# A change to a kernel

A Trainium2 kernel in Tile for eight cores. Each change is traced through the code before it is run; then its result is given, and at the end why.

## The inputs

From the reference program:

~~~python
kernel_name = 'mk_adj_preln_d2_adj_r2_9d2d4d'
~~~

The reference program's inputs, by name, type and shape, before any split over the cores:

~~~text
x: bfloat16 [8192, 128]
adj: bfloat16 [8192, 8192]
L0_gnn_W: bfloat16 [128, 128]
L0_gnn_b: bfloat16 [128]
L1_gnn_w_par: bfloat16 [256]
L1_gnn_b_par: bfloat16 [1]
L1_gnn_w_chi: bfloat16 [256]
L1_gnn_b_chi: bfloat16 [1]
~~~

## The kernel

This version passes the check below.

~~~python
import math
from contextlib import ExitStack
import concourse.bass as bass
from concourse import mybir
from concourse.masks import make_identity
from concourse.replica_groups import get_cc_xor_peer_info
BF = mybir.dt.bfloat16
F32 = mybir.dt.float32
I32 = mybir.dt.int32
AF = mybir.ActivationFunctionType
OP = mybir.AluOpType
ET = mybir.EngineType
GROUPS = [list(range(8))]
def input_shard_spec():
    return {}
def kernel(tc, ins, outs):
    nc = tc.nc
    adj, x = ins["adj"], ins["x"]
    out = outs[0]
    V, A, T_, G, S = nc.vector, nc.scalar, nc.tensor, nc.gpsimd, nc.sync
    with ExitStack() as top:
        ent = top.enter_context
        ent(tc.manual_schedule(engines={ET.PE, ET.Activation, ET.DVE, ET.SP}))
        cst = ent(tc.sbuf_pool(name="cst", bufs=1))
        bigp = ent(tc.sbuf_pool(name="big", bufs=1))
        dram = ent(tc.tile_pool(name="dram", bufs=1, space=bass.MemoryType.DRAM))
        pid = S.partition_id()
        AT = bigp.tile([128, 4, 32, 256], I32, name="AT")
        ATb = AT[:].bitcast(BF)
        t_dram = dram.tile([8, 128, 528], I32, name="t_dram")
        o_dram = dram.tile([8, 128, 1024], BF, name="o_dram")
        stN, stA = ExitStack(), ExitStack()
        natp = stN.enter_context(tc.sbuf_pool(name="nat", bufs=4, side="left"))
        pa = stA.enter_context(tc.sbuf_pool(name="pa", bufs=1, side="right"))
        ps = ent(tc.psum_pool(name="ps", bufs=1, reuse_waits="tile"))
        h_all = pa.tile([128, 8, 8, 128], BF, name="h_all")
        dis_all = [pa.tile([16, 128], F32, name=f"dis_all{m}") for m in range(4)]
        c = ent(
            tc.collective(
                replica_groups=GROUPS,
                shared_outs=[h_all[:]] + [d[:] for d in dis_all] + [t_dram[:], o_dram[:]],
                sems=8,
            )
        )
        nat = {}
        def load(n):
            k, pq = divmod(n, 4)
            T = nat[n] = natp.tile([128, 4096], BF, name="T")
            rows = adj[bass.ds(pid * 1024 + (pq * 256 + k * 64), 64), :]
            for p in range(4):
                S.dma_start(
                    out=T[32 * p : 32 * p + 32, :].rearrange("b (g c) -> b g c", c=256),
                    in_=rows.rearrange("(b h) (r p c) -> p b (h r) c", h=2, r=8, p=4)[p],
                )
        apid = A.partition_id()
        xb = cst.tile([128, 8, 128], BF, name="xb")
        xov = x[bass.ds(apid * 1024, 1024), :].rearrange("(p m a e) f -> p a m (e f)", p=4, m=4, a=32, e=2)
        for p in range(4):
            A.dma_start(out=xb[32 * p : 32 * p + 32].rearrange("a (m e) f -> a m (e f)", m=4), in_=xov[p])
        w_nat = cst.tile([128, 128], BF, name="w_nat")
        wsc = cst.tile([128, 4], BF, name="wsc")
        brow = cst.tile([1, 132], BF, name="brow")
        def load_weights():
            G.dma_start(out=w_nat[:], in_=ins["L0_gnn_W"][:, :])
            G.dma_start(out=wsc[:, 0:2], in_=ins["L1_gnn_w_par"][:].rearrange("(h f) -> f h", h=2))
            G.dma_start(out=wsc[:, 2:4], in_=ins["L1_gnn_w_chi"][:].rearrange("(h f) -> f h", h=2))
            G.dma_start(out=brow[:, 0:128], in_=ins["L0_gnn_b"][:].unsqueeze(0))
            G.dma_start(out=brow[:, 128:129], in_=ins["L1_gnn_b_par"][:].unsqueeze(0))
            G.dma_start(out=brow[:, 129:130], in_=ins["L1_gnn_b_chi"][:].unsqueeze(0))
        ident_f = cst.tile([128, 128], F32, name="ident_f")
        make_identity(nc, ident_f[:])
        ident_b = cst.tile([128, 128], BF, name="ident_b")
        V.tensor_copy(out=ident_b[:], in_=ident_f[:])
        sel = cst.tile([128, 32], F32, name="sel")
        V.reduce_sum(out=sel[:], in_=ident_f[:].rearrange("q (p b) -> q b p", p=4), axis=mybir.AxisListType.X)
        ones_row = cst.tile([1, 128], BF, name="ones_row")
        V.memset(ones_row[:], 1.0)
        ones_b = cst.tile([128, 1], BF, name="ones_b")
        V.memset(ones_b[:], 1.0)
        tiny = cst.tile([128, 1], F32, name="tiny")
        V.memset(tiny[:], 2.0**-63)
        ep5 = cst.tile([128, 1], F32, name="ep5")
        V.memset(ep5[:], 1e-5)
        x1 = cst.tile([128, 8, 128], F32, name="x1")
        wT = cst.tile([128, 128], BF, name="wT")
        bias_bc = cst.tile([128, 130], F32, name="bias_bc")
        dis_own = cst.tile([128, 8], F32, name="dis_own")
        hT = cst.tile([128, 1024], BF, name="hT")
        wrep = cst.tile([128, 2, 128], BF, name="wrep")
        t_src = cst.tile([128, 528], I32, name="t_src")
        t_own = t_src[:, 0:512].bitcast(BF).rearrange("q (t f) -> q t f", t=8)
        sr_own = t_src[:, 512:528].bitcast(F32).rearrange("q (t c) -> q t c", t=8)
        tT = cst.tile([128, 1024], BF, name="tT")
        h_own = pa.tile([128, 8, 128], BF, name="h_own")
        rs = pa.tile([128, 32], F32, name="rs")
        acc = ps.tile([128, 1024], F32, name="acc", tag="acc")
        for h in range(2):
            V.memset(acc[:, h * 512 : h * 512 + 512], 0.0)
        def trans(n):
            V.transpose(
                out=AT[:, n // 4, :, n % 4 * 64 : n % 4 * 64 + 64].rearrange("q m (b h) -> q h m b", h=2),
                in_=nat[n][:].bitcast(I32).rearrange("q (h m a) -> q h m a", h=2, a=32),
            )
        def rowsum(n, hh, on_dve):
            tin = nat[n][:, hh * 2048 : (hh + 1) * 2048]
            col = rs[:, 2 * n + hh : 2 * n + hh + 1]
            if on_dve:
                jv = natp.tile([128, 2048], BF, name="jv", bufs=1)
                V.tensor_scalar(out=jv[:], in0=tin, scalar1=1.0, scalar2=0.0, op0=OP.mult, op1=OP.add, accum_out=col)
            else:
                ja = natp.tile([128, 2048], BF, name="ja", bufs=1)
                A.activation(out=ja[:], in_=tin, func=AF.Copy, accum_out=col)
        def l0_mm(r, m, e, lo, hi):
            rhs = ATb[:, :, r * 4 + m, :].rearrange("q k (i e) -> q k i e", e=2)
            if hi - lo <= 256:
                rhs = rhs[:, lo // 256, lo % 256 : lo % 256 + hi - lo, e]
            else:
                rhs = rhs[:, lo // 256 : hi // 256, :, e]
            T_.matmul(
                acc[:, lo:hi], lhsT=h_all[:, r, m * 2 + e, :], rhs=rhs,
                start=False, stop=False, skip_group_check=True,
            )
        prs, exs = {}, {}
        drow = [pa.tile([2, 128], F32, name=f"drow{k}") for k in range(4)]
        def chain_pe(k):
            pr = prs[k] = ps.tile([2, 128], F32, name="pr", tag="s0")
            for pq in range(4):
                T_.matmul(
                    pr[:, 32 * pq : 32 * pq + 32], lhsT=rs[:, k * 8 + pq * 2 : k * 8 + pq * 2 + 2], rhs=sel[:],
                    start=True, stop=True,
                )
        def chain_act(k):
            ex = exs[k] = pa.tile([2, 128], F32, name="ex", bufs=2)
            A.activation(out=ex[:], in_=prs[k][:], func=AF.Ln, bias=tiny[0:2, :])
            A.activation(out=ex[:], in_=ex[:], func=AF.Exp, scale=-0.5)
        def chain_out(k):
            V.scalar_tensor_tensor(
                out=drow[k][:], in0=prs[k][:], scalar=0.0, in1=exs[k][:], op0=OP.is_gt, op1=OP.mult
            )
            inc = c.remote_dma_broadcast_einops(
                dis_all[k][:], drow[k][:], remote_sem=c.sems[k], repeat="R p f -> S (R p) f"
            )
            c.wait_inc(c.sems[k], inc, acquire=[dis_all[k][:]])
        def chain_c(k):
            pd = ps.tile([128, 8, 2], F32, name="pd", tag="s1")
            T_.matmul(
                pd[:].rearrange("q r e -> q (r e)"), lhsT=dis_all[k][:], rhs=ident_f[0:16, 0:16], start=True, stop=True
            )
            if k == 3:
                for r in range(8):
                    for e in range(2):
                        hv = h_all[:, r, k * 2 + e, :]
                        V.tensor_scalar_mul(out=hv, in0=hv, scalar1=pd[:, r, e : e + 1])
                return
            dcol = pa.tile([128, 8, 2], F32, name="dcol", bufs=2)
            V.tensor_copy(out=dcol[:], in_=pd[:])
            nv = (2, 2, 4)[k]
            for r in range(nv):
                for e in range(2):
                    hv = h_all[:, r, k * 2 + e, :]
                    V.tensor_scalar_mul(out=hv, in0=hv, scalar1=dcol[:, r, e : e + 1])
            hv = h_all[:, nv:8, k * 2 : k * 2 + 2, :]
            G.tensor_tensor(
                out=hv, in0=hv, in1=dcol[:, nv:8, :].unsqueeze(3).to_broadcast([128, 8 - nv, 2, 128]), op=OP.mult
            )
        def xpart(k, lo, hi):
            for m in range(k):
                for r in range(8):
                    for e in range(2):
                        l0_mm(r, m, e, lo, hi)
        def ypart(k, rr=range(8), halves=(0, 1)):
            top_ = (k + 1) * 256
            for h2 in halves[: k // 2 + 1]:
                for r in rr:
                    for e in range(2):
                        l0_mm(r, k, e, h2 * 512, min(top_, h2 * 512 + 512))
        def ln_stats(src, pool, ts, mv, tag):
            st = pool.tile([128, len(ts), 6], F32, name=tag)
            for i, t in enumerate(ts):
                V.bn_stats(out=st[:, i, :], in_=src[:, t, :])
            for i, t in enumerate(ts):
                V.bn_aggr(out=mv[:, t, :], in_=st[:, i, :])
        def start_h():
            mv = pa.tile([128, 8, 2], F32, name="l0mv")
            ln_stats(xb, pa, range(8), mv, "l0st")
            rstd = pa.tile([128, 8], F32, name="l0rstd")
            A.activation(out=rstd[:], in_=mv[:, :, 1], func=AF.Ln, bias=ep5[:])
            A.activation(out=rstd[:], in_=rstd[:], func=AF.Exp, scale=-0.5)
            for t in range(8):
                V.tensor_scalar(
                    out=h_own[:, t, :], in0=xb[:, t, :], scalar1=mv[:, t, 0:1], scalar2=rstd[:, t : t + 1],
                    op0=OP.subtract, op1=OP.mult,
                )
            V.tensor_scalar_max(out=h_own[:], in0=h_own[:], scalar1=0.0)
            inc = c.remote_dma_broadcast_einops(
                h_all[:].rearrange("p r t f -> p r (t f)"), h_own[:].rearrange("p t f -> p (t f)"),
                remote_sem=c.sems[4], repeat="R p f -> S p R f",
            )
            c.wait_inc(c.sems[4], inc, acquire=[h_all[:]])
        def prep_weights():
            p0 = ps.tile([128, 128], BF, name="p0", tag="zB")
            T_.transpose(p0[:], w_nat[:], ident_b[:])
            V.tensor_copy(out=wT[:], in_=p0[:])
            p1 = ps.tile([128, 130], F32, name="p1", tag="zB")
            T_.matmul(p1[:], lhsT=ones_row[:], rhs=brow[:, 0:130], start=True, stop=True)
            V.tensor_copy(out=bias_bc[:], in_=p1[:])
            for c2 in range(2):
                V.tensor_copy(out=wrep[:, c2, :], in_=wsc[:, 2 * c2 : 2 * c2 + 1].to_broadcast([128, 128]))
            for t in range(8):
                G.tensor_tensor(out=x1[:, t, :], in0=xb[:, t, :], in1=bias_bc[:, 0:128], op=OP.add)
        A.preload_act_table_set("natural_log_exp_and_others")
        start_h()
        for n in range(16):
            k, i = divmod(n, 4)
            load(n)
            if i == 3:
                rowsum(n, 0, False)
                rowsum(n, 1, True)
                chain_pe(k)
                chain_act(k)
                trans(n)
                chain_out(k)
            else:
                trans(n)
                rowsum(n, 0, False)
                rowsum(n, 1, n % 2 == 1)
            if n == 1:
                load_weights()
            if n == 4:
                prep_weights()
            if i == 0 and k > 0:
                xpart(k - 1, (k - 1) * 256, k * 256)
            if i == 1 and k > 0:
                chain_c(k - 1)
                if k < 3:
                    ypart(k - 1)
                else:
                    xpart(3, 768, 896)
                    ypart(2, range(0, 5))
        ypart(2, range(5, 8))
        xpart(3, 896, 1024)
        pdo = ps.tile([128, 8], F32, name="pdo", tag="zB")
        for k in range(4):
            T_.matmul(
                pdo[:, 2 * k : 2 * k + 2], lhsT=drow[k][:], rhs=ident_f[0:2, 0:2], start=True, stop=True
            )
        V.tensor_copy(out=dis_own[:], in_=pdo[:])
        chain_c(3)
        stN.close()
        bp = ent(tc.sbuf_pool(name="bt", bufs=6, side="left", reuse_waits="tile"))
        bts = {}
        def load_b(g):
            s, m = divmod(g, 4)
            rk = (pid + s) % 8
            Bt = bts[g] = bp.tile([128, 2, 1024], BF, name="Bt")
            if g == 0:
                V.memset(Bt[0:1, 0, 0:1], 0.0)
            bsrc = adj[bass.ds(rk * 1024, 1024), bass.ds(pid * 1024, 1024)].rearrange(
                "(p m a e) c -> m p a e c", p=4, m=4, a=32, e=2
            )[m]
            for p in range(4):
                S.dma_start(out=Bt[32 * p : 32 * p + 32], in_=bsrc[p])
        pz = ps.tile([128, 8, 128], F32, name="pz", tag="zA")
        hTv = hT[:].rearrange("f (m q e) -> f m e q", m=4, e=2)
        mv = pa.tile([128, 8, 2], F32, name="l1mv")
        u = bp.tile([128, 8, 128], F32, name="u", bufs=1)
        ss = pa.tile([128, 8], F32, name="ss")
        def x1_half(h):
            ts = range(4 * h, 4 * h + 4)
            for t in ts:
                T_.matmul(pz[:, t, :], lhsT=hTv[:, t // 2, t % 2, :], rhs=wT[:], start=True, stop=True)
            for t in ts:
                V.scalar_tensor_tensor(
                    out=x1[:, t, :], in0=pz[:, t, :], scalar=dis_own[:, t : t + 1], in1=x1[:, t, :],
                    op0=OP.mult, op1=OP.add,
                )
            ln_stats(x1, pa, ts, mv, f"l1st{h}")
            for t in ts:
                V.tensor_scalar(
                    out=u[:, t, :], in0=x1[:, t, :], scalar1=mv[:, t, 0:1], scalar2=0.0,
                    op0=OP.subtract, op1=OP.max,
                )
        def squares(h):
            for t in range(4 * h, 4 * h + 4):
                sq = bp.tile([128, 128], F32, name="sq", bufs=2)
                A.activation(out=sq[:], in_=u[:, t, :], func=AF.Square, accum_out=ss[:, t : t + 1])
        ypart(3, halves=(0,))
        A.copy(out=hT[:, 0:512], in_=acc[:, 0:512])
        ypart(3, range(0, 4), (1,))
        x1_half(0)
        ypart(3, range(4, 8), (1,))
        for g in range(6):
            load_b(g)
        A.copy(out=hT[:, 512:1024], in_=acc[:, 512:1024])
        squares(0)
        x1_half(1)
        squares(1)
        def small(name, n=8):
            return pa.tile([128, n], F32, name=name)
        lnv, lns, rstd, d, nrm, rn, xc, co = (
            small(s) for s in ("lnv", "lns", "rstd1", "dd", "nrm", "rn", "xc", "co")
        )
        u12, l12, d12 = (small(s, 16) for s in ("u12", "l12", "d12"))
        A.activation(out=lnv[:], in_=mv[:, :, 1], func=AF.Ln, bias=ep5[:])
        A.activation(out=rstd[:], in_=lnv[:], func=AF.Exp, scale=-0.5)
        A.activation(out=lns[:], in_=ss[:], func=AF.Ln, bias=tiny[:])
        V.tensor_tensor(out=d[:], in0=lns[:], in1=lnv[:], op=OP.subtract)
        A.activation(out=nrm[:], in_=d[:], func=AF.Exp, scale=0.5)
        A.activation(out=rn[:], in_=d[:], func=AF.Exp, scale=-0.5)
        V.tensor_scalar(out=xc[:], in0=nrm[:], scalar1=1e-15, scalar2=1.0 - 1e-7, op0=OP.max, op1=OP.min)
        V.tensor_scalar_add(out=u12[:, 0:8], in0=xc[:], scalar1=1.0)
        V.tensor_scalar(out=u12[:, 8:16], in0=xc[:], scalar1=-1.0, scalar2=1.0, op0=OP.mult, op1=OP.add)
        A.activation(out=l12[:], in_=u12[:], func=AF.Ln)
        A.preload_act_table_set("sigmoid_and_others")
        V.tensor_scalar(out=d12[:, 0:8], in0=u12[:, 0:8], scalar1=-1.0, scalar2=1e-30, op0=OP.add, op1=OP.max)
        V.tensor_scalar(out=d12[:, 8:16], in0=u12[:, 8:16], scalar1=-1.0, scalar2=-1e-30, op0=OP.add, op1=OP.min)
        V.reciprocal(out=d12[:], in_=d12[:])
        V.scalar_tensor_tensor(out=rn[:], in0=rn[:], scalar=1e15, in1=rstd[:], op0=OP.min, op1=OP.mult)
        V.scalar_tensor_tensor(out=rn[:], in0=rn[:], scalar=0.5, in1=xc[:], op0=OP.mult, op1=OP.mult)
        V.tensor_tensor(out=l12[:], in0=l12[:], in1=d12[:], op=OP.mult)
        V.tensor_tensor(out=co[:], in0=l12[:, 0:8], in1=l12[:, 8:16], op=OP.add)
        V.scalar_tensor_tensor(out=co[:], in0=co[:], scalar=2.0, in1=rn[:], op0=OP.max, op1=OP.mult)
        for t in range(8):
            if t % 5 in (1, 3):
                A.activation(out=t_own[:, t, :], in_=u[:, t, :], func=AF.Copy, scale=co[:, t : t + 1])
            else:
                V.tensor_scalar_mul(out=t_own[:, t, :], in0=u[:, t, :], scalar1=co[:, t : t + 1])
        pts = [ps.tile([128, 512], BF, name=f"pt{h}", tag=("s1", "zB")[h]) for h in range(2)]
        psr = ps.tile([128, 8, 2], F32, name="psr", tag="s0")
        a_par = ps.tile([128, 1024], F32, name="a_par", tag="acc")
        a_chi = ps.tile([128, 1024], F32, name="a_chi", tag="zA")
        for h in range(2):
            for t in range(4 * h, 4 * h + 4):
                T_.transpose(pts[h][:, (t % 4) * 128 : (t % 4) * 128 + 128], t_own[:, t, :], ident_b[:])
        V.tensor_copy(out=tT[:, 0:512], in_=pts[0][:])
        A.copy(out=tT[:, 512:1024], in_=pts[1][:])
        for h in range(2):
            for t in range(4 * h, 4 * h + 4):
                T_.matmul(
                    psr[:, t, :], lhsT=tT[:, t * 128 : (t + 1) * 128], rhs=wsc[:, 1:4:2], start=True, stop=True
                )
            for m in range(2 * h, 2 * h + 2):
                T_.matmul(
                    a_par[:, m * 256 : (m + 1) * 256].rearrange("x (q e) -> x e q", e=2),
                    lhsT=wrep[:, 0, :], rhs=tT[:, m * 256 : (m + 1) * 256].rearrange("f (e q) -> f e q", e=2),
                    start=True, stop=True,
                )
        for c2 in range(2):
            V.tensor_scalar(
                out=sr_own[:, :, c2], in0=psr[:, :, c2], scalar1=bias_bc[:, 128 + c2 : 129 + c2],
                scalar2=None, op0=OP.add,
            )
        trow = tT[:].rearrange("f (m e p a) -> f p m a e", m=4, e=2, p=4)
        for p in range(4):
            T_.matmul(
                a_chi[:, p * 256 : (p + 1) * 256], lhsT=wrep[:, 1, :], rhs=trow[:, p], start=True, stop=True
            )
        inc = c.remote_dma_broadcast_einops(t_dram[:], t_src[:], remote_sem=c.sems[5], repeat="R p f -> S R p f")
        c.wait_inc(c.sems[5], inc, acquire=[t_dram[:]])
        stA.close()
        with (
            tc.sbuf_pool(name="pc", bufs=2, side="right", reuse_waits="tile") as pc,
        ):
            sup = [ps.tile([128, 512], F32, name=f"sup{h}", tag=f"s{h}") for h in range(2)]
            pidv = V.partition_id()
            tls = {}
            def chi_mm(ts_, m, e, Sc, last):
                scv = Sc[:, e, :].rearrange("q (p k w) -> q k p w", p=4, k=4)
                for h in range(2):
                    T_.matmul(
                        sup[h][:], lhsT=ts_[:, m * 2 + e, :], rhs=scv[:, 2 * h : 2 * h + 2], start=False, stop=last
                    )
            def load_t(s):
                tl = tls[s] = pc.tile([128, 528], I32, name="tl", bufs=3)
                S.dma_start(out=tl[:], in_=t_dram[bass.ds((pid + s) % 8, 1)].squeeze(0))
            for s in range(8):
                if s == 0:
                    ts_, srs = t_own, sr_own
                else:
                    tl = tls[s]
                    ts_ = tl[:, 0:512].bitcast(BF).rearrange("q (t f) -> q t f", t=8)
                    srs = tl[:, 512:528].bitcast(F32).rearrange("q (t c) -> q t c", t=8)
                rv = ((pidv + s) % 8) * 4
                for m in range(4):
                    if 4 * s + m >= 6:
                        load_b(4 * s + m)
                    Bt = bts[4 * s + m]
                    if m == 3 and s < 7:
                        load_t(s + 1)
                    Sp = pc.tile([128, 1024, 2], BF, name="Sp", bufs=3)
                    Sc = pc.tile([128, 2, 1024], BF, name="Sc", bufs=3)
                    for e in range(2):
                        A.activation(out=Sp[:, :, e], in_=a_par[:], func=AF.Sigmoid, bias=srs[:, m * 2 + e, 0:1])
                    for e in range(2):
                        A.activation(out=Sc[:, e, :], in_=a_chi[:], func=AF.Sigmoid, bias=srs[:, m * 2 + e, 1:2])
                    spv = Sp[:].rearrange("q (k i) e -> q k (i e)", k=4)
                    V.tensor_tensor(
                        out=spv, in0=spv, in1=ATb[:, :, bass.ds(rv + m, 1), :].squeeze(2), op=OP.mult
                    )
                    final = s == 7 and m == 3
                    if final:
                        for e in range(2):
                            V.tensor_tensor(out=Sc[:, e, :], in0=Sc[:, e, :], in1=Bt[:, e, :], op=OP.mult)
                    else:
                        V.tensor_tensor(out=Sc[:], in0=Sc[:], in1=Bt[:], op=OP.mult)
                    for e in range(2):
                        first = s == 0 and m == 0 and e == 0
                        for h in range(2):
                            T_.matmul(
                                sup[h][:], lhsT=ts_[:, m * 2 + e, :], rhs=Sp[:, h * 512 : (h + 1) * 512, e],
                                start=first, stop=False,
                            )
                        if not final:
                            chi_mm(ts_, m, e, Sc, False)
                    if final:
                        for e in range(2):
                            chi_mm(ts_, m, e, Sc, e == 1)
            A.preload_act_table_set("natural_log_exp_and_others")
            supT = pc.tile([128, 1024], BF, name="supT", tag="Sp", bufs=3)
            sqT = pc.tile([128, 1024], BF, name="sqT", tag="Sp", bufs=3)
            for h in range(2):
                A.activation(out=sqT[:, h * 512 : h * 512 + 512], in_=sup[h][:], func=AF.Square)
                V.tensor_copy(out=supT[:, h * 512 : h * 512 + 512], in_=sup[h][:])
            pq = ps.tile([128, 8], F32, name="pq", tag="zB")
            pns = [ps.tile([128, 4, 128], BF, name=f"pn{h}", tag=("acc", "zA")[h]) for h in range(2)]
            sv = supT[:].rearrange("f (m q e) -> f m e q", m=4, e=2)
            sqv = sqT[:].rearrange("f (m q e) -> f m e q", m=4, e=2)
            ssq = pc.tile([128, 8], F32, name="ssq", bufs=1)
            for t in range(8):
                T_.matmul(pq[:, t : t + 1], lhsT=sqv[:, t // 2, t % 2, :], rhs=ones_b[:], start=True, stop=True)
            for t in range(8):
                T_.transpose(pns[t // 4][:, t % 4, :], sv[:, t // 2, t % 2, :], ident_b[:])
            def small_d(name):
                return pc.tile([128, 8], F32, name=name, bufs=1)
            lc, n1, e2, rn2, th = (small_d(s) for s in ("lc", "n1", "e2", "rn2", "th"))
            V.tensor_scalar_max(out=ssq[:], in0=pq[:], scalar1=2.0**-63)
            A.activation(out=ssq[:], in_=ssq[:], func=AF.Ln)
            V.tensor_scalar_min(out=lc[:], in0=ssq[:], scalar1=2.0 * math.log(20.0))
            A.activation(out=n1[:], in_=lc[:], func=AF.Exp, scale=0.5)
            A.activation(out=e2[:], in_=n1[:], func=AF.Exp, scale=2.0)
            A.activation(out=rn2[:], in_=ssq[:], func=AF.Exp, scale=-0.5)
            V.tensor_scalar_add(out=th[:], in0=e2[:], scalar1=1.0)
            V.reciprocal(out=th[:], in_=th[:])
            V.scalar_tensor_tensor(out=th[:], in0=e2[:], scalar=-1.0, in1=th[:], op0=OP.add, op1=OP.mult)
            V.scalar_tensor_tensor(
                out=th[:], in0=th[:], scalar=1.0 - 1e-5, in1=rn2[:], op0=OP.min, op1=OP.mult
            )
            ob = pc.tile([128, 8, 128], BF, name="ob", tag="Sc", bufs=3)
            for t in (6, 7, 0, 1, 2, 3, 4, 5):
                src = pns[t // 4][:, t % 4, :]
                if t > 5:
                    tm = pc.tile([128, 128], F32, name="tm", bufs=2)
                    A.activation(out=tm[:], in_=src, func=AF.Copy, scale=th[:, t : t + 1])
                    G.tensor_tensor(out=ob[:, t, :], in0=tm[:], in1=x1[:, t, :], op=OP.add)
                else:
                    V.scalar_tensor_tensor(
                        out=ob[:, t, :], in0=src, scalar=th[:, t : t + 1], in1=x1[:, t, :], op0=OP.mult, op1=OP.add
                    )
            ov = out[:, :].rearrange("(rp m a e) f -> m rp a (e f)", rp=32, m=4, a=32, e=2)
            oo = out[0:1024, :].rearrange("(p m a e) f -> p a m (e f)", p=4, m=4, a=32, e=2)
            iv = o_dram[:].rearrange("r (p a) (m g) -> m (r p) a g", p=4, m=4)
            obf = ob[:].rearrange("q t f -> q (t f)")
            for arm in tc.SwitchCoreId(engines=[ET.Pool, ET.SP, ET.Activation], n=128):
                r = arm.logical % 8
                base = arm.logical - r
                if r == 0:
                    for h in range(2):
                        for p in range(4):
                            src = obf[32 * p : 32 * p + 32, h * 512 : h * 512 + 512]
                            eng = S if p % 2 == 0 else A
                            eng.dma_start(
                                out=oo[p, :, 2 * h : 2 * h + 2], in_=src.rearrange("a (m g) -> a m g", m=2)
                            )
                    for h in range(2):
                        tot = sum(
                            get_cc_xor_peer_info(base + q, q).peer_dma_mask.bit_count() for q in range(1, 8)
                        )
                        c.wait_inc(c.sems[6 + h], tot, acquire=[o_dram[:, :, h * 512 : h * 512 + 512]])
                        for m in range(2 * h, 2 * h + 2):
                            eng = S if m % 2 == 0 else A
                            eng.dma_start(out=ov[m, 4:], in_=iv[m, 4:])
                else:
                    to = get_cc_xor_peer_info(arm.logical, r)
                    for h in range(2):
                        c.remote_dma(
                            o_dram[r, :, h * 512 : h * 512 + 512], obf[:, h * 512 : h * 512 + 512],
                            remote_sem=c.sems[6 + h], pid=to.peer_pid, routing_id=to.peer_routing_id,
                            dma_engine_mask=to.peer_dma_mask,
                        )
~~~

## The check

Each version is built for the chip and then run in the instruction-level simulator with its race detector on. The run must end, and the outputs must be finite and agree with the reference within bounds. A version can fail by a data race, a semaphore race, a deadlock, NaN or inf, wrong values, a read of memory that it has not written, or a refusal by the build. The simulator fills memory that was never written with NaN and refuses most reads of bytes that still belong to an earlier tile. Tile gives a tile its slot at its first write; tiles of one tag take their slots in the order in which the code first writes them, while other ready work may be reordered; a deadlock over slots is found when the kernel is built. The race detector takes semaphore waits and drains, with what follows from them, as order. Queue order serves between TensorE's matmuls and transposes, except in the row-tile case below; on another engine it does not order a compute instruction's write after an earlier compute instruction's read, whatever the distance. It also counts as data races, when nothing orders them, two engines on one PSUM bank and 32-partition quadrant, reads included; two matmuls from different row tiles of one tiling mode into one bank and quadrant; and two Pool instructions in which different Q7 cores both read or both write the same 16 partitions, the cores being counted from each operand's start partition. A wait on an engine's compute instruction covers its earlier compute instructions. Most reads of SBUF or PSUM bytes last written under another tensor's name are refused, padding included.

## Change 1, to the kernel above

~~~diff
--- before.py
+++ after.py
@@ -34,11 +34,12 @@
         pa = stA.enter_context(tc.sbuf_pool(name="pa", bufs=1, side="right"))
         ps = ent(tc.psum_pool(name="ps", bufs=1, reuse_waits="tile"))
         h_all = pa.tile([128, 8, 8, 128], BF, name="h_all")
-        dis_all = [pa.tile([16, 128], F32, name=f"dis_all{m}") for m in range(4)]
+        dis_t = pa.tile([128, 256], F32, name="dis_t")
+        dis_all = [dis_t[32 * k : 32 * k + 8, :] for k in range(4)]
         c = ent(
             tc.collective(
                 replica_groups=GROUPS,
-                shared_outs=[h_all[:]] + [d[:] for d in dis_all] + [t_dram[:], o_dram[:]],
+                shared_outs=[h_all[:]] + [dis_t[:], t_dram[:], o_dram[:]],
                 sems=8,
             )
         )
@@ -121,47 +122,65 @@
                 start=False, stop=False, skip_group_check=True,
             )
         prs, exs = {}, {}
-        drow = [pa.tile([2, 128], F32, name=f"drow{k}") for k in range(4)]
+        drow_t = pa.tile([128, 256], F32, name="drow_t")
+        drow = [drow_t[32 * k : 32 * k + 1, :] for k in range(4)]
+        def pe_rowsum(n):
+            k, i = divmod(n, 4)
+            if i == 0:
+                prs[k] = ps.tile([1, 512], F32, name="pr", tag="s0")
+            for rm in range(32):
+                T_.matmul(
+                    prs[k][:, i * 128 : i * 128 + 128], lhsT=ones_b[:], rhs=ATb[:, k, rm, i * 128 : i * 128 + 128],
+                    start=rm == 0, stop=rm == 31,
+                )
         def chain_pe(k):
-            pr = prs[k] = ps.tile([2, 128], F32, name="pr", tag="s0")
+            pr = prs[k] = ps.tile([1, 256], F32, name="pr", tag="s0")
+            prv = pr[:].rearrange("o (q e) -> o q e", e=2)
             for pq in range(4):
-                T_.matmul(
-                    pr[:, 32 * pq : 32 * pq + 32], lhsT=rs[:, k * 8 + pq * 2 : k * 8 + pq * 2 + 2], rhs=sel[:],
-                    start=True, stop=True,
-                )
+                for e in range(2):
+                    c0 = k * 8 + pq * 2 + e
+                    T_.matmul(
+                        prv[:, 32 * pq : 32 * pq + 32, e], lhsT=rs[:, c0 : c0 + 1], rhs=sel[:], start=True, stop=True
+                    )
         def chain_act(k):
-            ex = exs[k] = pa.tile([2, 128], F32, name="ex", bufs=2)
-            A.activation(out=ex[:], in_=prs[k][:], func=AF.Ln, bias=tiny[0:2, :])
+            if k < 2:
+                deg = pa.tile([1, 256], F32, name="deg", bufs=1)
+                V.reduce_sum(
+                    out=deg[:], in_=prs[k][:].rearrange("o (c e) -> o c e", e=2), axis=mybir.AxisListType.X
+                )
+                prs[k] = deg
+            ex = exs[k] = pa.tile([1, 256], F32, name="ex", bufs=1)
+            A.activation(out=ex[:], in_=prs[k][:], func=AF.Ln, bias=tiny[0:1, :])
             A.activation(out=ex[:], in_=ex[:], func=AF.Exp, scale=-0.5)
         def chain_out(k):
             V.scalar_tensor_tensor(
-                out=drow[k][:], in0=prs[k][:], scalar=0.0, in1=exs[k][:], op0=OP.is_gt, op1=OP.mult
+                out=drow[k], in0=prs[k][:], scalar=0.0, in1=exs[k][:], op0=OP.is_gt, op1=OP.mult
             )
             inc = c.remote_dma_broadcast_einops(
-                dis_all[k][:], drow[k][:], remote_sem=c.sems[k], repeat="R p f -> S (R p) f"
-            )
-            c.wait_inc(c.sems[k], inc, acquire=[dis_all[k][:]])
+                dis_all[k], drow[k], remote_sem=c.sems[k], repeat="R p f -> S (R p) f"
+            )
+            c.wait_inc(c.sems[k], inc, acquire=[dis_all[k]])
         def chain_c(k):
-            pd = ps.tile([128, 8, 2], F32, name="pd", tag="s1")
-            T_.matmul(
-                pd[:].rearrange("q r e -> q (r e)"), lhsT=dis_all[k][:], rhs=ident_f[0:16, 0:16], start=True, stop=True
-            )
+            pd = ps.tile([128, 2, 8], F32, name="pd", tag="s1")
+            dv = dis_all[k].rearrange("r (q e) -> r e q", e=2)
+            for e in range(2):
+                T_.matmul(pd[:, e, :], lhsT=dv[:, e, :], rhs=ident_f[32 * k : 32 * k + 8, 32 * k : 32 * k + 8], start=True, stop=True)
             if k == 3:
                 for r in range(8):
                     for e in range(2):
                         hv = h_all[:, r, k * 2 + e, :]
-                        V.tensor_scalar_mul(out=hv, in0=hv, scalar1=pd[:, r, e : e + 1])
+                        V.tensor_scalar_mul(out=hv, in0=hv, scalar1=pd[:, e, r : r + 1])
                 return
-            dcol = pa.tile([128, 8, 2], F32, name="dcol", bufs=2)
+            dcol = pa.tile([128, 2, 8], F32, name="dcol", bufs=2)
             V.tensor_copy(out=dcol[:], in_=pd[:])
             nv = (2, 2, 4)[k]
             for r in range(nv):
                 for e in range(2):
                     hv = h_all[:, r, k * 2 + e, :]
-                    V.tensor_scalar_mul(out=hv, in0=hv, scalar1=dcol[:, r, e : e + 1])
+                    V.tensor_scalar_mul(out=hv, in0=hv, scalar1=dcol[:, e, r : r + 1])
             hv = h_all[:, nv:8, k * 2 : k * 2 + 2, :]
             G.tensor_tensor(
-                out=hv, in0=hv, in1=dcol[:, nv:8, :].unsqueeze(3).to_broadcast([128, 8 - nv, 2, 128]), op=OP.mult
+                out=hv, in0=hv, in1=dcol[:].rearrange("q e r -> q r e")[:, nv:8, :].unsqueeze(3).to_broadcast([128, 8 - nv, 2, 128]), op=OP.mult
             )
         def xpart(k, lo, hi):
             for m in range(k):
@@ -206,24 +225,37 @@
             V.tensor_copy(out=bias_bc[:], in_=p1[:])
             for c2 in range(2):
                 V.tensor_copy(out=wrep[:, c2, :], in_=wsc[:, 2 * c2 : 2 * c2 + 1].to_broadcast([128, 128]))
-            for t in range(8):
-                G.tensor_tensor(out=x1[:, t, :], in0=xb[:, t, :], in1=bias_bc[:, 0:128], op=OP.add)
         A.preload_act_table_set("natural_log_exp_and_others")
         start_h()
         for n in range(16):
             k, i = divmod(n, 4)
             load(n)
-            if i == 3:
+            if k < 2:
+                trans(n)
+                if i == 0 and k > 0:
+                    chain_act(k - 1)
+                    chain_out(k - 1)
+                pe_rowsum(n)
+            elif i == 3:
                 rowsum(n, 0, False)
                 rowsum(n, 1, True)
                 chain_pe(k)
                 chain_act(k)
+                if k == 3:
+                    chain_out(k)
                 trans(n)
-                chain_out(k)
+                if k < 3:
+                    chain_out(k)
             else:
                 trans(n)
                 rowsum(n, 0, False)
+                if n == 8:
+                    chain_act(1)
+                    chain_out(1)
                 rowsum(n, 1, n % 2 == 1)
+            if n == 10:
+                for t in range(8):
+                    G.tensor_tensor(out=x1[:, t, :], in0=xb[:, t, :], in1=bias_bc[:, 0:128], op=OP.add)
             if n == 1:
                 load_weights()
             if n == 4:
@@ -241,9 +273,11 @@
         xpart(3, 896, 1024)
         pdo = ps.tile([128, 8], F32, name="pdo", tag="zB")
         for k in range(4):
-            T_.matmul(
-                pdo[:, 2 * k : 2 * k + 2], lhsT=drow[k][:], rhs=ident_f[0:2, 0:2], start=True, stop=True
-            )
+            for e in range(2):
+                T_.matmul(
+                    pdo[:, 2 * k + e : 2 * k + e + 1], lhsT=drow[k].rearrange("o (q e) -> o e q", e=2)[:, e, :],
+                    rhs=ident_f[32 * k : 32 * k + 1, 32 * k : 32 * k + 1], start=True, stop=True,
+                )
         V.tensor_copy(out=dis_own[:], in_=pdo[:])
         chain_c(3)
         stN.close()
~~~

### Trace

1. The diff, in order.
   - `dis_all`: four [16,128] tiles become partition slices `dis_t[32k:32k+8, :]` of one [128,256] F32 tile; `shared_outs` follows.
   - `drow`: slices `drow_t[32k:32k+1, :]` of one tile.
   - `pe_rowsum` (new): sums on TensorE into `pr` [1,512], tag `s0`.
   - `chain_pe`: `pr` is now [1,256], two matmuls per `pq`.
   - `chain_act`: for k<2 a reduction into `deg`; `ex` is [1,256], bufs=1.
   - `chain_out`, `chain_c`: new slices; `pd` is [128,2,8], tag `s1`, two K=8 matmuls at partition 32k.
   - `x1` bias add: moved from `prep_weights` to n==10.
   - Main loop: reordered for k<2, with `chain_act`/`chain_out` of k-1 at n=4 and n=8; for k=3 `chain_out` precedes `trans`.
   - `pdo`: eight K=1 matmuls at partitions 0, 32, 64, 96, tag `zB`.

2. Does `pe_rowsum` sum the right elements? `trans(n)` writes `AT[:, k, :, i*64:i*64+64]`, which in bf16 is columns i*128..i*128+127, laid out as (local row 2b+h, column parity e). Partition, the 32 values of rm, and e together cover 128*32*2 = 8192 columns. The matmul with `ones_b` sums partitions, the loop sums rm, and the reduction over "o (c e) -> o c e" sums e, giving 256 degrees at index 64*pq + local. The sums come out complete.

3. Does the k>=2 path use the same order? `prv[:, 32*pq+b, e]` lies at (32pq+b)*2+e = 64pq + 2b + e, with e being the half `hh` held in `rs` column 8k+2pq+e. For k=2, pq=0 the columns are 16 and 17; for k=3, pq=3 they are 30 and 31. Only these are read, and n=8..15 write them through `rowsum`, so the unwritten columns 0..15 of `rs` stay unread.

4. Accumulation flags in `pr`: four groups share the bank, each with `start=rm == 0` and 32 matmuls, the groups running one after another. The Trainium skill's PSUM page says `first_mm` clears bits, not data, over the whole bank and written quadrants. Group 0 is finished when group 1 clears, and no later matmul adds to it. For k=0, n=0..3 fill columns 0..511, exactly 2 KiB.

5. Slot order on `s0`, one buffer: `pr` of k=0 is read by `chain_act(0)` at n=4, before `pe_rowsum(4)` first writes k=1. `chain_act(1)` at n=8 precedes `chain_pe(2)` at n=11. For k<2 `prs[k] = deg`, so `chain_out` no longer touches PSUM. For k=2, Activation and VectorE both read `pr` until `chain_out(2)`, before `chain_pe(3)` at n=15. `deg` is read by `chain_out(0)` before k=1 rewrites it, and `ex` likewise. No slot cycle appears.

6. Is each `dis_all[k]` there before `chain_c(k)`? `chain_out(0)` at n=4 precedes `chain_c(0)` at n=5; `chain_out(1)` at n=8 precedes n=9; `chain_out(2)` at n=11 precedes n=13; k=3 runs after the loop. Eight ranks send one row each into rows 32k..32k+7. The reads name only those eight rows, so no uninitialised partition is read. Separate semaphores 0..3 remain.

7. Values in `chain_c`: `dv[:, e, :]` is [8,128], taking q*2+e; the identity block at [32k:32k+8] has ones on its diagonal. So `pd[q, e, r]` is rank r's value 2q+e, matching `h_all[:, r, k*2+e, :]` and the swapped `dcol` indices. Start partitions 0/32/64/96 are the ones the TensorE page names. Both operands start at the same partition.

8. Row tiles in `chain_c`: K=8 at partition 32k takes row tile k. Within one call both matmuls are from one row tile. Between calls, `pd` of k+1 reuses the `s1` slot only after VectorE has read `pd` of k, and that read waited on the matmuls. The order passes through VectorE, so these do not overlap.

9. Other moved items: `x1` reads `bias_bc`, written at n=4, at n=10, and is read again only in `x1_half`. Per-partition space: `dis_t` 1024 against 2048, `drow_t` 1024 against 2048, `ex` 1024 against 1024, `deg` 1024 new; it shrinks by 1024 bytes.

10. Now `pdo`, one [128,8] F32 tile, 32 bytes per partition, in one bank. `pdo[:, 2*k+e]` spans all 128 partitions, hence all four quadrants. `lhsT=drow[k]...[:, e, :]` is [1,128] at partition 32k; `rhs=ident_f[32 * k : 32 * k + 1, ...]` starts there too. The trips:
   - k=0, e=0 and 1: row tile 0, columns 0 and 1.
   - k=1: row tile 32, columns 2 and 3.
   - k=2: row tile 64, columns 4 and 5.
   - k=3: row tile 96, columns 6 and 7.
   
   Before the diff all four were K=2 at partition 0, a single row tile.

11. Does anything order k=0 against k=1? Both are on TensorE, adjacent, with only possible waits on VectorE's `drow_t` writes. Those writes come from `chain_out`, which depends on nothing in `pdo`, so no wait leads back to the earlier matmul. VectorE reads `pdo` only after all eight. The PSUM page states that different row tiles may not access one bank at the same time and that software must synchronise them; two such writes into one bank and quadrant raise the collision error, and single-column ones can give silently wrong sums. The stated check exempts row tiles from queue order. Disjoint columns do not help, since the conflict is by bank and quadrant. The page on automated synchronisation likewise gives such pairs queue order only. The suspicion stands.

12. Weighing: the arithmetic, order and slots close. The `pdo` matmuls conflict on every schedule, at k=0 against k=1 first, with k=2 and k=3 repeating it. A refusal over the partition-96 operands has no printed support. The forecast is a data race: TensorE writes from different row tiles into `pdo`'s bank with no wait between them.

Verdict before the run: it fails with a data race (chance of passing: 8 in 100).

### Result

The version failed with a data race.

~~~text
concourse.bass_interp.WorkerRaceCondition: Worker process crashed during simulation: 1 (exit code 1), 2 (exit code 1), 3 (exit code 1), 4 (exit code 1), 5 (exit code 1), 6 (exit code 1), 7 (exit code 1), 8 (exit code 1)
Worker 1 raised bass_rust.PsumBankConflict: PSUM bank conflict (core 0): PE WRITE(pdo_893) and the earlier PE WRITE(pdo_893) both use PSUM bank 3, partitions 0-31, and nothing orders them: the earlier instruction is PE instruction #956 and engine PE is only synchronized with PE instructions through #834. PSUM collision: two Tensor Engine matmuls from different row tiles (stationary operands at SBUF partitions 0 and 32, tiling mode 32x128) write the same PSUM bank quadrant (partitions 0-127 and 0-127) without ordering. The PE array runs different row tiles of one tiling mode concurrently; on tr [cut]
Prior Instruction I-895 :  PE Matmult out=[dt.float32@pdo_893_set+1:[[8, 128], [1, 1]]] in=[dt.float32@ident_f_133_set:[[128, 1], [1, 1]], dt.float32@drow_t_163_set+1:[[256, 1], [2, 128]]] start_tensor_calc=True stop_tensor_calc=True tile_size=(32, 128) tile_position=(0, 0)  layer=timed_kernel
Current Instruction I-896 :  PE Matmult out=[dt.float32@pdo_893_set+2:[[8, 128], [1, 1]]] in=[dt.float32@ident_f_133_set+4128:[[128, 1], [1, 1]], dt.float32@drow_t_163_set+8192:[[256, 1], [2, 128]]] start_tensor_calc=True stop_tensor_calc=True tile_size=(32, 128) tile_position=(32, 0)  layer=timed_kernel
Prior Instruction Traceback:
File "kernel.py", line 277, in kernel
T_.matmul(
Current Instruction Traceback:
File "kernel.py", line 277, in kernel
T_.matmul(
(The other workers' errors are in this exception's
~~~

## Trying a fix

Steps 10 and 11 found this: I-895 (`drow[0]`, row tile 0) and I-896 (`drow[1]`, row tile 32) both write `pdo_893` in bank 3, with PE synchronized only through #834. Each k needs its own `pdo`, read by VectorE before the next row tile writes the bank.

~~~diff
--- before.py
+++ after.py
@@ -272,12 +272,12 @@
         ypart(2, range(5, 8))
         xpart(3, 896, 1024)
-        pdo = ps.tile([128, 8], F32, name="pdo", tag="zB")
         for k in range(4):
+            pdo = ps.tile([128, 2], F32, name="pdo", tag="zB")
             for e in range(2):
                 T_.matmul(
-                    pdo[:, 2 * k + e : 2 * k + e + 1], lhsT=drow[k].rearrange("o (q e) -> o e q", e=2)[:, e, :],
+                    pdo[:, e : e + 1], lhsT=drow[k].rearrange("o (q e) -> o e q", e=2)[:, e, :],
                     rhs=ident_f[32 * k : 32 * k + 1, 32 * k : 32 * k + 1], start=True, stop=True,
                 )
-        V.tensor_copy(out=dis_own[:], in_=pdo[:])
+            V.tensor_copy(out=dis_own[:, 2 * k : 2 * k + 2], in_=pdo[:])
         chain_c(3)
         stN.close()
~~~

Tag `zB` has one slot, so the matmuls of k+1 wait for the VectorE copy of k, which waited for both matmuls of k. That is the pattern of `pd` in `chain_c`. The two matmuls of one k share a row tile, so queue order serves. The four copies fill all eight columns of `dis_own`, and no SBUF or PSUM space is added. The main risk is a later fault that this one hid, after `chain_c(3)`. Chance of passing: 84 in 100.

The patched version passed the check.

The run confirms that the matmuls of the four row tiles into tag `zB` are now ordered; the patched version was not run on a chip. The patch cures the fault: each `pdo` is copied by VectorE before the next row tile writes the bank. It gives up the back-to-back issue of all eight matmuls, since TensorE now waits for VectorE between one k and the next. Change 1 stays whole otherwise. The rule asks for less than the sentence that each k needs its own `pdo`, read by VectorE before the next row tile writes the bank: output tiles in separate banks, one for each row tile, would also keep the writes apart, without that wait.

## Why change 1 failed

The deciding rule comes from the Trainium skill's PSUM page and the message: matmuls of different row tiles of one tiling mode may not write one bank and quadrant unordered. Before the change, each `drow[k]` was its own tile starting at partition 0, paired with `ident_f[0:2, 0:2]`, so one row tile did all the work and queue order was enough. The page measured silently wrong sums on trn2 at 1-2 columns, so a chip is exposed too (not run).

The trace in hindsight. The verdict before the run was right, and by the reported cause. Steps 10 and 11 decided it.

Step 9 is false in one clause: "is read again only in `x1_half`". `x1` is also read at the end, where `ob` adds `x1[:, t, :]`, and `bias_bc` is read again for `sr_own`. Both reads come after n=10, so the slip had no bearing on the result. The step's byte count holds: `dis_all` was four tiles of 512 bytes, 2048, now 1024; `drow` likewise; `ex` was two buffers of 512, now one of 1024; `deg` adds 1024. That is 2048 + 2048 + 1024 = 5120 before and 1024 + 1024 + 1024 + 1024 = 4096 after.

Step 8's ordering of `pd` through VectorE is consistent with the patched version, which keeps `chain_c` as it was and passed with the same pattern in the `pdo` loop.

To carry over. When small TensorE operands move to different start partitions (0, 32, 64, 96), list every matmul that shares an output bank and quadrant and look for a wait between those of different row tiles, or give each row tile its own bank; disjoint columns do not separate them.
